# A change to a kernel

A Trainium2 kernel in raw Bass. Each change is traced through the code before it is run; then its result is given, and at the end why.

## The inputs

From the reference program:

~~~python
kernel_name = 'mk_cond_seq_d2_seqx_r4_5a461b'
~~~

The reference program's inputs, by name, type and shape:

~~~text
x: float32 [2, 1024, 256]
itok_B_0_7: int32 [2]
condB_safetyscore: float32 [2]
L0_cond_Wi: float32 [8, 256, 1024]
L0_cond_bi: float32 [8, 1024]
L0_cond_Wo: float32 [8, 1024, 256]
L0_cond_bo: float32 [8, 256]
L0_cond_gamma: float32 [8, 256]
L0_cond_beta: float32 [8, 256]
L1_cond_U: float32 [256, 32]
L1_cond_V: float32 [256, 32]
L1_cond_safety_bias: float32 [256]
L1_cond_gate_w1: float32 [64, 256]
L1_cond_gate_b1: float32 [64]
L1_cond_gate_w2: float32 [1, 64]
L1_cond_gate_b2: float32 [1]
L1_cond_resp_w: float32 [256, 32]
L1_cond_resp_b: float32 [256]
~~~

## The kernel

This version passes the check below. Parts that the changes do not touch are left out, as marked.

~~~python
from contextlib import ExitStack
import concourse.bass as bass
from concourse import mybir
P = 128
F32 = mybir.dt.float32
F32R = mybir.dt.float32r
I32 = mybir.dt.int32
ALU = mybir.AluOpType
ACT = mybir.ActivationFunctionType
AX_X = mybir.AxisListType.X
B, S, H = 2, 1024, 256
E, F = 8, 1024
R = 32
GH = 64
BT = 512
NB = B * S // BT
BPS = NB // B
TB = BT // P
TPS = S // P
NT = B * TPS
KH = H // P
# ... lines 22 to 27 stand in the diff
                    gate_w1, gate_b1, gate_w2, gate_b2, resp_w, resp_b, out):
    x_v = x.rearrange("b (n p) h -> p (b n) h", p=P)
    out_v = out.rearrange("b (n p) h -> p (b n) h", p=P)
    Wi_rows = Wi.rearrange("e h i -> (e h) i")
    Wo_rows = Wo.rearrange("e i h -> (e i) h")
    bi_rows = bi.rearrange("e (a p) -> (e a) p", p=P)
    with ExitStack() as ctx:
        def sb(name, shape, dt=F32):
            return ctx.enter_context(nc.sbuf_tensor(name, shape, dt))
        def bank(name):
            return ctx.enter_context(nc.psum_tensor(name, [P, 512], F32))
        def sem(name):
            return ctx.enter_context(nc.semaphore(name))
        xr = sb("xr", [P, NT, H])
        xT_hi = sb("xT_hi", [P, 2, KH, BT], F32R)
        xT_lo = sb("xT_lo", [P, 2, KH, BT], F32R)
        wi_raw = sb("wi_raw", [P, KH, F])
        wo_raw = sb("wo_raw", [P, NI, H])
        wi_hi = sb("wi_hi", [P, B, KH, F], F32R)
        wi_lo = sb("wi_lo", [P, B, KH, F], F32R)
        wo_hi = sb("wo_hi", [P, B, NI, H], F32R)
        wo_lo = sb("wo_lo", [P, B, NI, H], F32R)
        hf = sb("hf", [P, UPB, BT])
# ... lines 51 to 57 stand in the diff
        biT = sb("biT", [P, B * NI])
        bn6 = sb("bn6", [P, NT, 6])
        mv = sb("mv", [P, NT, 2])
        ve = sb("ve", [P, NT])
        rstd = sb("rstd", [P, NT])
        idx = sb("idx", [1, B], I32)
        ident = sb("ident", [P, P])
# ... lines 65 to 68 left out
        UV = sb("UV", [P, 2, KH, R])
        rw = sb("rw", [P, KH, R])
        UT = sb("UT", [R, H])
        rwT = sb("rwT", [R, H])
        mask = sb("mask", [2 * R, R])
        eye2 = sb("eye2", [2 * R, R])
        gram = sb("gram", [2 * R, R])
        gs = sb("gs", [2 * R, 2 * R])
        gs_row = sb("gs_row", [2 * R, 2, 2 * R])
# ... lines 78 to 83 stand in the diff
        gs_rn = sb("gs_rn", [2 * R, 1])
        Ln = sb("Ln", [2 * R, R])
        LnT = sb("LnT", [2 * R, R])
        gw_sb = sb("gw_sb", [2 * R, R])
        uo_top = sb("uo_top", [R, R])
        urep = sb("urep", [P, KH, 3, R])
        vtv = sb("vtv", [R, 3, R])
        ur = sb("ur", [R, H])
        g_hi = sb("g_hi", [P, H], F32R)
        resp_rhs = sb("resp_rhs", [P, H], F32R)
        bias_raw = sb("bias_raw", [P, H])
# ... lines 95 to 101 stand in the diff
        w2c = sb("w2c", [GH, 1])
        w2rep = sb("w2rep", [GH, P])
        b2c = sb("b2c", [P, 1])
        b2h = sb("b2h", [P, 1])
# ... lines 106 to 108 left out
        h1 = sb("h1", [GH, B])
        act_t = sb("act_t", [P, B])
        act_s = sb("act_s", [P, B])
        strength = sb("strength", [P, B])
        up = [bank(f"up{i}") for i in range(UPB)]
        dn = [bank(f"dn{i}") for i in range(2)]
        tp = [bank(f"tp{i}") for i in range(2)]
        misc = bank("misc")
        idx_in = sem("idx_in")
        x_in = [sem(f"x_in{i}") for i in range(NB)]
# ... lines 119 to 126 left out
        out_done = sem("out_done")
# ... lines 128 to 135 left out
        tx_lo = sem("tx_lo")
        th_done = sem("th_done")
        th_out = sem("th_out")
# ... lines 139 to 149 left out
        gelu_done = sem("gelu_done")
        hlo_done = sem("hlo_done")
        down_done = sem("down_done")
        r_done = sem("r_done")
# ... lines 154 to 160 left out
        hs_done = sem("hs_done")
        key_done = sem("key_done")
        row_done = sem("row_done")
        f_done = sem("f_done")
        gsu_done = sem("gsu_done")
        alg_pe = sem("alg_pe")
        alg_dve = sem("alg_dve")
        rhs_dve = sem("rhs_dve")
        pj_done = sem("pj_done")
        pj_hi = sem("pj_hi")
        pj_lo = sem("pj_lo")
# ... lines 172 to 190 stand in the diff
        def wo_cut(t, b, c):
            return t[:, b, c * KCUT:(c + 1) * KCUT, :]
        @block.sync
        def _(sp):
            sp.dma_start(idx[:], itok.rearrange("(a n) -> a n", a=1)).then_inc(idx_in, 16)
            sp.dma_start(xr[:, 0:TB, :], x_v[:, 0:TB, :]).then_inc(x_in[0], 16)
            sp.dma_start(UV[:, 0, :, :], U.rearrange("(k p) r -> p k r", p=P)).then_inc(uv_in, 16)
            sp.wait_ge(idx_in, 16)
            e = [sp.value_load(idx[0:1, b:b + 1], min_val=0, max_val=E - 1) for b in range(B)]
            def wi_of(b):
                return Wi_rows[bass.ds(e[b] * H, H), :].rearrange("(k p) i -> p k i", p=P)
            def wo_of(b):
                return Wo_rows[bass.ds(e[b] * F, F), :].rearrange("(k p) h -> p k h", p=P)
            def rows_of(b):
                for j, src in enumerate((bo, gamma, beta)):
                    sp.dma_start(rows3[0:1, b, j, :], src[bass.ds(e[b], 1), :]).then_inc(rows_in[b], 16)
            for c in range(WC):
                cut = slice(c * WCUT, (c + 1) * WCUT)
                sp.dma_start(wi_raw[:, :, cut], wi_of(0)[:, :, cut]).then_inc(wi_in[c], 16)
                if c == 0:
                    for b in range(B):
                        sp.dma_start(bi_sb[b * NI:(b + 1) * NI, :],
                                     bi_rows[bass.ds(e[b] * NI, NI), :]).then_inc(bi_in, 16)
            rows_of(0)
            sp.dma_start(wo_raw[:], wo_of(0)).then_inc(wo_in[0], 16)
            sp.dma_start(xr[:, TB:2 * TB, :], x_v[:, TB:2 * TB, :]).then_inc(x_in[1], 16)
            sp.dma_start(w1_sb[:], gate_w1).then_inc(gate_in, 16)
            sp.dma_start(b1c[:], gate_b1.rearrange("(n a) -> n a", a=1)).then_inc(gate_in, 16)
            sp.dma_start(w2c[:], gate_w2.rearrange("a n -> n a")).then_inc(gate_in, 16)
            sp.dma_start(b2c[:], gate_b2.rearrange("(a n) -> a n", a=1).to_broadcast([P, 1])).then_inc(gate_in, 16)
            sp.dma_start(sc_sb[:], score.rearrange("(a n) -> a n", a=1).to_broadcast([P, B])).then_inc(gate_in, 16)
            sp.dma_start(rw[:], resp_w.rearrange("(k p) r -> p k r", p=P)).then_inc(rw_in, 16)
            rows_of(1)
            sp.wait_ge(consts, 3)
            for j, src in enumerate((resp_b, safety_bias, resp_b, safety_bias)):
                sp.dma_start(bias_raw[96 + j:97 + j, :],
                             src.rearrange("(a n) -> a n", a=1)).then_inc(bias_in, 16)
            sp.wait_ge(wi0_hi, WC)
            sp.wait_ge(wi0_lo, WC)
            sp.dma_start(wi_raw[:], wi_of(1)).then_inc(wi_in[WC], 16)
            for i in range(2, NB):
                sp.dma_start(xr[:, i * TB:(i + 1) * TB, :],
                             x_v[:, i * TB:(i + 1) * TB, :]).then_inc(x_in[i], 16)
            sp.wait_ge(wo0_hi, WC)
# ... lines 235 to 249 stand in the diff
            g = nc.gpsimd
            count = {}
            def finish(ins, done=pool_seq):
                count[done.name] = count.get(done.name, 0) + 1
                ins.then_inc(done, 1)
                pool.wait_ge(done, count[done.name])
            finish(g.memset(ident[:], 0.0))
            finish(g.affine_select(out=ident[:], in_=ident[:], compare_op=ALU.not_equal, fill=1.0, base=0,
                                   pattern=[[-1, P]], channel_multiplier=1), consts)
            finish(g.memset(below[:], 1.0))
# ... lines 260 to 265 stand in the diff
            def gs_factor(i):
                pool.wait_ge(row_done, i + 1)
                d = gs_row[:, i % 2, i:i + 1]
                finish(g.tensor_tensor(gs_n[:, i:i + 1], d, half_pos[0:2 * R, :], ALU.pow))
                finish(g.tensor_scalar(gs_ne[:, i:i + 1], gs_n[:, i:i + 1], GS_EPS, None, ALU.add))
                finish(g.tensor_tensor(gs_f[:, i:i + 1], gs_ne[:, i:i + 1], neg_two[0:2 * R, :],
                                       ALU.pow), f_done)
            def wo_lo_part(b, c, hi_done, n, done):
                pool.wait_ge(hi_done, n)
                finish(g.tensor_tensor(wo_cut(wo_lo, b, c), wo_raw[:, c * KCUT:(c + 1) * KCUT, :],
                                       wo_cut(wo_hi, b, c).bitcast(F32), ALU.subtract), done)
            def wi_lo_part(c):
                pool.wait_ge(w1_hi, c + 1)
                finish(g.tensor_tensor(wi_cut(wi_lo, 1, c), wi_raw[:, :, c * WCUT:(c + 1) * WCUT],
                                       wi_cut(wi_hi, 1, c).bitcast(F32), ALU.subtract), wi1_lo_p)
            def spread_rows(b):
                pool.wait_ge(rows_in[b], 48)
                finish(g.partition_broadcast(bc3[:, b, :, :].rearrange("p j h -> p (j h)"),
                                             rows3[0:1, b, :, :].rearrange("p j h -> p (j h)")), bc_done)
            def add_bo(d):
                if d % TB == 0:
                    pool.wait_ge(tx_done, KH * (d // TB + 1))
                finish(g.tensor_tensor(xr[:, d, :], xr[:, d, :], bc3[:, d // TPS, 0, :], ALU.add), xb_done)
# ... lines 289 to 305 stand in the diff
                            wo_lo_part(0, c, wo0_hi, c + 1, wo0_lo_p)
                        elif it == 6:
                            add_bo(1)
                            add_bo(2)
# ... lines 310 to 326 stand in the diff
            nc.scalar.activation(act_t[:, 0:1], ident[:, 0:1], ACT.Gelu)
            act.dma_start(UV[:, 1, :, :], V.rearrange("(k p) r -> p k r", p=P)).then_inc(uv_in, 16)
# ... lines 329 to 339 stand in the diff
                act.wait_ge(up_done, u + 1)
                if u >= UPB:
                    act.wait_ge(hlo_done, u - UPB + 1)
                bias = biT[:, b * NI + it:b * NI + it + 1]
                nc.scalar.activation(hf[:, u % UPB, :], up[u % UPB][:], ACT.Gelu, bias=bias)
                nc.scalar.activation(h_hi[:, it, :], up[u % UPB][:], ACT.Gelu, bias=bias)\
                  .then_inc(gelu_done, 1)
            def w1_part(n):
                m, c = divmod(n, WC)
                if m == 0:
                    act.wait_ge(wi_in[WC], 16)
                    o, raw = wi_cut(wi_hi, 1, c), wi_raw[:, :, c * WCUT:(c + 1) * WCUT]
                else:
# ... lines 353 to 367 stand in the diff
                nc.scalar.activation(wi_cut(wi_hi, 0, c), wi_raw[:, :, c * WCUT:(c + 1) * WCUT],
                                     ACT.Copy).then_inc(wi0_hi, 1)
            tx_evac(0, 0)
# ... lines 371 to 374 left out
            nc.scalar.activation(biT[:], misc[:, 0:B * NI], ACT.Copy).then_inc(setup_act, 1)
            act.wait_ge(setup_act, 1)
            for blk in range(NB):
                for it in range(NI):
# ... lines 379 to 386 stand in the diff
                if blk == 0:
                    act.wait_ge(gate_in, 80)
                    nc.scalar.activation(mod_t[:], sc_sb[:], ACT.Tanh, scale=0.5).then_inc(gate_act, 1)
                    act.wait_ge(setup_pe, 2)
                    nc.scalar.activation(w1T[:].rearrange("p k n -> p (k n)"), misc[:, 0:KH * GH],
                                         ACT.Copy).then_inc(setup_act, 1)
                    act.wait_ge(setup_pe, 3)
                    nc.scalar.activation(UT[:], misc[0:R, 0:H], ACT.Copy)
                    nc.scalar.activation(rwT[:], misc[0:R, H:2 * H], ACT.Copy).then_inc(setup_act, 1)
# ... lines 396 to 410 stand in the diff
            seq = [0]
            def link(ins):
                seq[0] += 1
                ins.then_inc(dve_seq, 1)
                dve.wait_ge(dve_seq, seq[0])
            def tx_rest(blk, k):
                dve.wait_ge(tx_hi, KH * blk + k + 1)
                v.tensor_tensor(xT_lo[:, blk % 2, k, :], tp[k][:],
                                xT_hi[:, blk % 2, k, :].bitcast(F32), ALU.subtract).then_inc(tx_lo, 1)
            def wi_rest(b, c, done):
                v.tensor_tensor(wi_cut(wi_lo, b, c), wi_raw[:, :, c * WCUT:(c + 1) * WCUT],
                                wi_cut(wi_hi, b, c).bitcast(F32), ALU.subtract).then_inc(done, 1)
            def wo_rest(b, c, done):
                v.tensor_tensor(wo_cut(wo_lo, b, c), wo_raw[:, c * KCUT:(c + 1) * KCUT, :],
                                wo_cut(wo_hi, b, c).bitcast(F32), ALU.subtract).then_inc(done, 1)
            def gs_spread(i):
                if i < R:
                    if i > 0:
                        dve.wait_ge(gsu_done, i)
                    v.stream_shuffle(gs_row[:, i % 2, i:], gs[:, i:], [i] * R).then_inc(row_done, 1)
            def gs_keys(i):
                if i + 1 < R:
                    dve.wait_ge(f_done, i + 1)
                    v.scalar_tensor_tensor(out=gs_c[:, i:i + 1], in0=gs[:, i:i + 1],
                                           scalar=gs_f[:, i:i + 1], in1=mask[:, i:i + 1],
                                           op0=ALU.mult, op1=ALU.mult).then_inc(key_done, 1)
            def gs_eliminate(i):
                if i + 1 < R:
                    cols = slice(i + 1, R + i + 1)
                    dve.wait_ge(key_done, i + 1)
                    v.scalar_tensor_tensor(out=gs[:, cols], in0=gs_row[:, i % 2, cols],
                                           scalar=gs_c[:, i:i + 1], in1=gs[:, cols],
                                           op0=ALU.mult, op1=ALU.subtract, reverse1=True)\
                     .then_inc(gsu_done, 1)
            def gs_step(i):
                gs_keys(i)
                gs_eliminate(i)
                gs_spread(i + 1)
            def h_low(u):
                dve.wait_ge(gelu_done, u + 1)
                v.tensor_tensor(h_lo[:, u % NI, :], hf[:, u % UPB, :],
                                h_hi[:, u % NI, :].bitcast(F32), ALU.subtract).then_inc(hlo_done, 1)
            def ln_sum(d):
                dve.wait_ge(xb_done, d + 1)
                dve.wait_ge(down_done, d + 1)
                v.tensor_tensor(xr[:, d, :], dn[d % 2][:, 0:H], xr[:, d, :], ALU.add).then_inc(r_done, 1)
            def ln_partial(d):
                dve.wait_ge(r_done, d + 1)
                v.bn_stats(bn6[:, d, :], xr[:, d, :]).then_inc(bn_done, 1)
# ... lines 460 to 462 left out
            def ln_guard(d):
                dve.wait_ge(mv_done, d + 1)
                v.tensor_scalar(ve[:, d:d + 1], mv[:, d, 1:2], LN_EPS, None, ALU.add).then_inc(stat_done, 1)
            def ln_gamma(d):
                dve.wait_ge(mv_done, d + 1)
                v.scalar_tensor_tensor(out=xr[:, d, :], in0=xr[:, d, :], scalar=mv[:, d, 0:1],
                                       in1=bc3[:, d // TPS, 1, :], op0=ALU.subtract, op1=ALU.mult)\
                 .then_inc(y_done, 1)
            def ln_beta(d):
                dve.wait_ge(y_done, d + 1)
                dve.wait_ge(rstd_done, d + 1)
# ... lines 474 to 493 stand in the diff
                rows = slice(q * R, (q + 1) * R)
                v.tensor_copy(mask[rows, :], below[rows, rows])
                v.tensor_copy(eye2[rows, :], ident[rows, rows])
                v.tensor_copy(gs[rows, R:2 * R], ident[rows, rows])
            link(v.tensor_tensor(row_t[96:P, 0:1], ident[96:P, 96:97], ident[96:P, 97:98], ALU.add))
            link(v.tensor_tensor(row_m[96:P, :], ident[96:P, 98:99], ident[96:P, 99:100], ALU.add))
            link(v.tensor_tensor(row_w[96:P, :], row_t[96:P, 0:1], row_m[96:P, :], ALU.subtract))
            dve.wait_ge(gram_pe, 1)
            v.tensor_copy(gram[:], dn[0][0:2 * R, 0:R])
            link(v.tensor_copy(gs[:, 0:R], dn[0][0:2 * R, 0:R]))
# ... lines 504 to 508 left out
            gs_step(0)
            for blk in range(NB):
                for it in range(NI):
                    u = blk * NI + it
# ... lines 513 to 520 stand in the diff
                        c = it - 2
                        v.tensor_copy(wo_cut(wo_hi, 0, c), wo_raw[:, c * KCUT:(c + 1) * KCUT, :])\
                         .then_inc(wo0_hi, 1)
                    h_low(u)
                    if blk == 0 and it >= NI - WD:
                        c = it - (NI - WD) + WC - WD
                        dve.wait_ge(wo0_hi, c + 1)
                        wo_rest(0, c, wo0_lo_d)
                    if blk >= 1 and it == 0:
                        ln_beta(blk * TB - 1)
                    if blk == 1 and it in (1, 3):
                        c = WC - WD + it // 2
                        dve.wait_ge(w1_hi, c + 1)
                        wi_rest(1, c, wi1_lo_d)
                    if blk == BPS and it in (1, 4):
# ... lines 536 to 552 stand in the diff
                    v.tensor_copy(w2rep[:], w2c[:].to_broadcast([GH, P]))
# ... lines 554 to 592 stand in the diff
                        v.scalar_tensor_tensor(out=resp_rhs[96:P, :], in0=bias_raw[96:P, :],
                                               scalar=row_m[96:P, :], in1=g_hi[96:P, :].bitcast(F32),
# ... lines 595 to 617 stand in the diff
                pe.wait_ge(x_in[blk], 16)
                if blk == 1:
                    pe.wait_ge(tx_lo, k + 1)
                elif blk >= 2:
                    pe.wait_ge(th_out, KH * (blk - 2) + k + 1)
                for t in range(TB):
# ... lines 624 to 640 stand in the diff
                if u >= UPB:
                    pe.wait_ge(gelu_done, u - UPB + 1)
                cut = slice(it * P, (it + 1) * P)
                parts = [(wi_hi, xT_hi), (wi_lo, xT_hi), (wi_hi, xT_lo)]
                for k in range(KH):
                    for n, (w, xs) in enumerate(parts):
                        if it == 0:
                            pe.wait_ge(tx_lo if xs is xT_lo else tx_hi, KH * blk + k + 1)
                        if blk == 0 and k == 0 and xs is xT_hi:
                            pe.wait_ge(wi0_lo if w is wi_lo else wi0_hi, it * WC // NI + 1)
                        if blk == BPS and it == 0 and k == 0 and n == 0:
                            pe.wait_ge(wi1_lo_p, WC - WD)
                            pe.wait_ge(wi1_lo_d, WD)
                        last = nc.tensor.matmul(up[u % UPB][:], w[:, b, k, cut], xs[:, s, k, :],
                                                start=(k == 0 and n == 0),
                                                stop=(k == KH - 1 and n == len(parts) - 1))
                last.then_inc(up_done, 1)
            def down_tile(d):
                blk, t = divmod(d, TB)
                b = blk // BPS
                if d >= 2:
                    pe.wait_ge(r_done, d - 1)
                cut = slice(t * P, (t + 1) * P)
                new_wo = t == 0 and blk in (0, BPS)
                parts = [(h_hi, wo_hi), (h_lo, wo_hi), (h_hi, wo_lo)] if new_wo else \
                        [(h_hi, wo_hi), (h_hi, wo_lo), (h_lo, wo_hi)]
                if t == 0:
                    order = [(k, part) for part in parts for k in range(NI)]
                else:
                    order = [(k, part) for k in range(NI) for part in parts]
                for n, (k, (h, w)) in enumerate(order):
                    if t == 0:
                        pe.wait_ge(hlo_done if h is h_lo else gelu_done, blk * NI + k + 1)
                    if new_wo:
# ... lines 675 to 678 left out
                        elif w is wo_hi:
                            pe.wait_ge(w1_hi, WC + c + 1)
                        elif blk == 0:
# ... lines 682 to 684 left out
                    last = nc.tensor.matmul(dn[d % 2][:, 0:H], h[:, k, cut], w[:, b, k, :],
                                            start=(n == 0), stop=(n == len(order) - 1))
                    if blk == 3:
# ... lines 688 to 752 stand in the diff
            x_transposes(0, 0)
            pe.wait_ge(uv_in, 32)
            for m in range(2):
                for k in range(KH):
                    last = nc.tensor.matmul(dn[0][m * R:(m + 1) * R, 0:R], UV[:, m, k, :], UV[:, m, k, :],
                                            start=(k == 0), stop=(k == KH - 1))
            last.then_inc(gram_pe, 1)
            x_transposes(0, 1)
            pe.wait_ge(bi_in, 32)
            nc.tensor.transpose(misc[:, 0:B * NI], bi_sb[:], ident[0:B * NI, 0:B * NI])\
              .then_inc(setup_pe, 1)
# ... lines 764 to 771 stand in the diff
                for t in range(TB):
                    if blk == 0 and t == 1:
                        pe.wait_ge(gate_in, 80)
                        pe.wait_ge(setup_act, 1)
                        for k in range(KH):
                            last = nc.tensor.transpose(misc[:, k * GH:(k + 1) * GH],
                                                       w1_sb[:, k * P:(k + 1) * P], ident[0:GH, 0:GH])
                        last.then_inc(setup_pe, 1)
                    if blk == 0 and t == 2:
                        pe.wait_ge(rw_in, 16)
                        pe.wait_ge(setup_act, 2)
                        for k in range(KH):
                            nc.tensor.transpose(misc[0:R, k * P:(k + 1) * P], UV[:, 0, k, :], ident[:])
                        for k in range(KH):
# ... lines 786 to 808 stand in the diff
        "L1_cond_resp_b"]
def kernel(**inputs):
    import numpy as _np
# ... lines 812 to 820 left out
    out = nc.dram_tensor("out_0", (B, S, H), _mybir.dt.float32, kind="ExternalOutput").ap()
# ... lines 822 to 824 left out
~~~

## The check

Each version is built for the chip and then run in the instruction-level simulator with its race detector on. The run must end, and the outputs must be finite and agree with the reference within bounds. A version can fail by a data race, a semaphore race, a deadlock, NaN or inf, wrong values, a read of memory that it has not written, or a refusal by the build. The simulator fills memory that was never written with NaN and refuses most reads of bytes that still belong to an earlier tile. The race detector takes semaphore waits and drains, with what follows from them, as order. Queue order serves between TensorE's matmuls and transposes, except in the row-tile case below; on another engine it does not order a compute instruction's write after an earlier compute instruction's read, whatever the distance. It also counts as data races, when nothing orders them, two engines on one PSUM bank and 32-partition quadrant, reads included; two matmuls from different row tiles of one tiling mode into one bank and quadrant; and two Pool instructions in which different Q7 cores both read or both write the same 16 partitions, the cores being counted from each operand's start partition. A wait on an engine's compute instruction covers its earlier compute instructions. Most reads of SBUF or PSUM bytes last written under another tensor's name are refused, padding included.

## Change 1, to the kernel above

~~~diff
--- before.py
+++ after.py
@@ -22,6 +22,9 @@
 NI = F // P
 WC = 4
 UPB = 3
+GROUPS = tuple((b * TB, TB) for b in range(NB - 1)) + ((NT - 4, 2), (NT - 2, 2))
+PROJ_ORDER = (0, 1, 3, 2, 4)
+RESP_ORDER = (0, 2, 4, 6, NT - 4, NT - 8, NT - 6, NT - 2)
 LN_EPS = 1e-12
 GS_EPS = 1e-8
 def cond_seq_kernel(nc, x, itok, score, Wi, bi, Wo, bo, gamma, beta, U, V, safety_bias,
@@ -51,7 +54,7 @@
         h_hi = sb("h_hi", [P, NI, BT], F32R)
         h_lo = sb("h_lo", [P, NI, BT], F32R)
         hsT = sb("hsT", [P, NB, KH, BT])
-        hs_sum = sb("hs_sum", [P, NB, KH])
+        hs_sum = sb("hs_sum", [P, len(GROUPS), KH])
         rows3 = sb("rows3", [1, B, 3, H])
         bc3 = sb("bc3", [P, B, 3, H])
         bi_sb = sb("bi_sb", [B * NI, P])
@@ -78,6 +81,8 @@
         gs_n = sb("gs_n", [2 * R, R])
         gs_ne = sb("gs_ne", [2 * R, R])
         gs_f = sb("gs_f", [2 * R, R])
+        ones = sb("ones", [P, 1])
+        scaled = sb("scaled", [P, 2, H])
         gs_c = sb("gs_c", [2 * R, R])
         gs_d = sb("gs_d", [2 * R, R])
         gs_dn = sb("gs_dn", [2 * R, 1])
@@ -95,7 +100,7 @@
         row_w = sb("row_w", [P, 1])
         row_m = sb("row_m", [P, 1])
         row_t = sb("row_t", [P, 2])
-        proj = sb("proj", [P, NB, BT], F32R)
+        proj = sb("proj", [P, NT * P], F32R)
         w1_sb = sb("w1_sb", [GH, H])
         w1T = sb("w1T", [P, KH, GH])
         b1c = sb("b1c", [GH, 1])
@@ -172,19 +177,25 @@
         z_done = sem("z_done")
         g_act = sem("g_act")
         str_done = sem("str_done")
+        sum_pe = sem("sum_pe")
+        sum_dve = sem("sum_dve")
         fin_pe = sem("fin_pe")
         fin_dve = sem("fin_dve")
+        fin_act = sem("fin_act")
+        fin_pool = sem("fin_pool")
         dve_seq = sem("dve_seq")
         pool_seq = sem("pool_seq")
         block = ctx.enter_context(nc.Block())
         WCUT = F // WC
         KCUT = NI // WC
         WD = 2
-        resp_banks = [up[2], dn[0], dn[1]]
+        resp_banks = [up[2], misc, up[2], misc, up[2], misc, dn[0], dn[1]]
+        POOL_PAIR = len(RESP_ORDER) - 2
+        gate_banks = [misc, tp[1]]
         WARM = 10
-        GS_UNITS = ((0, 2, 4, 6), (0, 2, 3, 5, 6), (0, 2, 3, 5, 6), (0, 2, 3, 5, 6))
-        gs_places = [(0, -1)] + [(blk, place) for blk in range(NB)
-                                 for place in GS_UNITS[blk] + tuple(range(NI, NI + TB))]
+        GS_BLOCK = tuple(("up", it) for it in range(0, NI, 2)) + (("turn", 0),) \
+            + tuple(("down", t) for t in range(TB))
+        gs_places = [(0, "start", 0)] + [(blk,) + place for blk in range(NB) for place in GS_BLOCK]
         gs_at = {place: i for i, place in enumerate(gs_places) if i < R}
         def wi_cut(t, b, c):
             return t[:, b, :, c * WCUT:(c + 1) * WCUT]
@@ -235,15 +246,15 @@
             sp.wait_ge(wo0_lo_d, WD)
             sp.wait_ge(wo0_lo_p, WC - WD)
             sp.dma_start(wo_raw[:], wo_of(1)).then_inc(wo_in[1], 16)
-            n = 0
-            for d in range(0, TPS, 2):
-                sp.wait_ge(fin_dve, d + 2)
+            for j, d in enumerate(RESP_ORDER):
+                if j == POOL_PAIR:
+                    continue
+                sp.wait_ge(fin_dve, j + 1 - (j > POOL_PAIR))
                 sp.dma_start(out_v[:, d:d + 2, :], xr[:, d:d + 2, :]).then_inc(out_done, 16)
-                n += 16
-            for d in range(TPS, NT):
-                sp.wait_ge(fin_dve, d + 1)
-                sp.dma_start(out_v[:, d, :], xr[:, d, :]).then_inc(out_done, 16)
-                n += 16
+            d = RESP_ORDER[POOL_PAIR]
+            sp.wait_ge(fin_pool, 1)
+            sp.dma_start(out_v[:, d:d + 2, :], xr[:, d:d + 2, :]).then_inc(out_done, 16)
+            n = 16 * len(RESP_ORDER)
             sp.wait_ge(out_done, n)
         @block.gpsimd
         def _(pool):
@@ -260,6 +271,7 @@
             finish(g.affine_select(out=below[:], in_=below[:], compare_op=ALU.is_gt, fill=0.0, base=0,
                                    pattern=[[-1, P]], channel_multiplier=1), consts)
             finish(g.memset(half_pos[:], 0.5))
+            finish(g.memset(ones[:], 1.0))
             finish(g.memset(half_neg[:], -0.5))
             finish(g.memset(neg_two[:], -2.0))
             finish(g.memset(bias_raw[:], 0.0), consts)
@@ -289,17 +301,17 @@
             def inv_std(d):
                 pool.wait_ge(stat_done, d + 1)
                 finish(g.tensor_tensor(rstd[:, d:d + 1], ve[:, d:d + 1], half_neg[:], ALU.pow), rstd_done)
-            def gs_next(blk, place):
-                i = gs_at.get((blk, place), R)
+            def gs_next(blk, phase, n):
+                i = gs_at.get((blk, phase, n), R)
                 if i + 1 < R:
                     gs_factor(i + 1)
             gs_factor(0)
-            gs_next(0, -1)
+            gs_next(0, "start", 0)
             spread_rows(0)
             add_bo(0)
             for blk in range(NB):
                 for it in range(NI):
-                    gs_next(blk, it)
+                    gs_next(blk, "up", it)
                     if blk == 0:
                         if it in (3, 5):
                             c = (it - 3) // 2
@@ -310,17 +322,21 @@
                         elif it == 7:
                             add_bo(3)
                     elif it % 2 == 1:
-                        if blk == BPS and it == 1:
-                            spread_rows(1)
                         add_bo(blk * TB + it // 2)
+                gs_next(blk, "turn", 0)
                 for t in range(TB):
-                    gs_next(blk, NI + t)
+                    gs_next(blk, "down", t)
                     inv_std(blk * TB + t)
                     if blk == 0 and t >= TB - (WC - WD):
                         wi_lo_part(t - (TB - (WC - WD)))
                     if blk == BPS - 1 and t >= TB - (WC - WD):
                         c = t - (TB - (WC - WD))
                         wo_lo_part(1, c, w1_hi, WC + c + 1, wo1_lo_p)
+                    if blk == BPS - 1 and t == 0:
+                        spread_rows(1)
+            d = RESP_ORDER[POOL_PAIR]
+            pool.wait_ge(fin_act, 1)
+            finish(g.tensor_tensor(xr[:, d:d + 2, :], scaled[:], xr[:, d:d + 2, :], ALU.add), fin_pool)
         @block.scalar
         def _(act):
             act.wait_ge(consts, 1)
@@ -329,11 +345,19 @@
             def tx_evac(blk, k):
                 act.wait_ge(tx_done, KH * blk + k + 1)
                 nc.scalar.activation(xT_hi[:, blk % 2, k, :], tp[k][:], ACT.Copy).then_inc(tx_hi, 1)
-            def th_evac(blk):
+            def th_evac(g):
+                d, n = GROUPS[g]
+                blk, t = divmod(d, TB)
+                o = hsT[:, blk, :, t * P:(t + n) * P]
+                if g == len(GROUPS) - 1:
+                    act.wait_ge(th_done, KH * g + 1)
+                    nc.scalar.activation(o, tp[0][:, 0:KH * n * P].rearrange("p (k t) -> p k t", k=KH),
+                                         ACT.Copy).then_inc(th_out, 1)
+                    return
                 for k in range(KH):
-                    act.wait_ge(th_done, KH * blk + k + 1)
-                    nc.scalar.activation(hsT[:, blk, k, :], tp[k][:], ACT.Copy,
-                                         accum_out=hs_sum[:, blk, k:k + 1]).then_inc(th_out, 1)
+                    act.wait_ge(th_done, KH * g + k + 1)
+                    nc.scalar.activation(o[:, k, :], tp[k][:, 0:n * P], ACT.Copy,
+                                         accum_out=hs_sum[:, g, k:k + 1]).then_inc(th_out, 1)
             def gelu(u):
                 blk, it = divmod(u, NI)
                 b = blk // BPS
@@ -353,15 +377,18 @@
                     act.wait_ge(wo_in[1], 16)
                     o, raw = wo_cut(wo_hi, 1, c), wo_raw[:, c * KCUT:(c + 1) * KCUT, :]
                 nc.scalar.activation(o, raw, ACT.Copy).then_inc(w1_hi, 1)
-            def proj_hi(blk):
-                act.wait_ge(pj_done, blk + 1)
-                nc.scalar.activation(proj[0:96, blk, :], up[blk % 2][0:96, :], ACT.Copy).then_inc(pj_hi, 1)
+            def proj_hi(j):
+                d, n = GROUPS[PROJ_ORDER[j]]
+                act.wait_ge(pj_done, j + 1)
+                nc.scalar.activation(proj[0:96, d * P:(d + n) * P], up[j % 2][0:96, 0:n * P],
+                                     ACT.Copy).then_inc(pj_hi, 1)
             def gate(b):
+                z = gate_banks[b]
                 act.wait_ge(z_done, 2 * b + 1)
-                nc.scalar.activation(h1[:, b:b + 1], misc[0:GH, 0:1], ACT.Relu, bias=b1c[:],
+                nc.scalar.activation(h1[:, b:b + 1], z[0:GH, 4:5], ACT.Relu, bias=b1c[:],
                                      scale=1.0 / S).then_inc(g_act, 1)
                 act.wait_ge(z_done, 2 * b + 2)
-                nc.scalar.activation(act_t[:, b:b + 1], misc[:, 4:5], ACT.Tanh, bias=b2h[:],
+                nc.scalar.activation(act_t[:, b:b + 1], z[:, 8:9], ACT.Tanh, bias=b2h[:],
                                      scale=0.5).then_inc(g_act, 1)
             def w0_part(c):
                 act.wait_ge(wi_in[c], 16)
@@ -379,8 +406,6 @@
                     gelu(blk * NI + it)
                     if blk == 0 and it + 2 < WC:
                         w0_part(it + 2)
-                    if blk >= 1 and it == 5:
-                        th_evac(blk - 1)
                 if blk + 1 < NB:
                     for k in range(KH):
                         tx_evac(blk + 1, k)
@@ -396,15 +421,23 @@
                 if blk < BPS:
                     for c in range(WC):
                         w1_part(blk * WC + c)
+                if blk >= 1:
+                    th_evac(blk - 1)
                 if blk == 2:
                     act.wait_ge(gate_dve, 1)
                     gate(0)
-                if blk == 3:
-                    for i in range(3):
-                        proj_hi(i)
+            proj_hi(0)
+            proj_hi(1)
             th_evac(3)
+            proj_hi(2)
+            proj_hi(3)
+            th_evac(4)
             gate(1)
-            proj_hi(3)
+            proj_hi(4)
+            act.wait_ge(fin_pe, POOL_PAIR + 1)
+            act.wait_ge(str_done, 2)
+            nc.scalar.activation(scaled[:].rearrange("p t h -> p (t h)"), resp_banks[POOL_PAIR][:],
+                                 ACT.Copy, scale=strength[:, 1:2]).then_inc(fin_act, 1)
         @block.vector
         def _(dve):
             v = nc.vector
@@ -474,20 +507,24 @@
                 v.scalar_tensor_tensor(out=xr[:, d, :], in0=xr[:, d, :], scalar=rstd[:, d:d + 1],
                                        in1=bc3[:, d // TPS, 2, :], op0=ALU.mult, op1=ALU.add)\
                  .then_inc(hs_done, 1)
-            def proj_rest(blk):
-                dve.wait_ge(pj_hi, blk + 1)
-                v.tensor_tensor(proj[64:96, blk, :], up[blk % 2][64:96, :],
-                                proj[64:96, blk, :].bitcast(F32), ALU.subtract).then_inc(pj_lo, 1)
+            def proj_rest(j):
+                d, n = GROUPS[PROJ_ORDER[j]]
+                o = proj[64:96, d * P:(d + n) * P]
+                dve.wait_ge(pj_hi, j + 1)
+                v.tensor_tensor(o, up[j % 2][64:96, 0:n * P], o.bitcast(F32), ALU.subtract)\
+                 .then_inc(pj_lo, 1)
             def gate_strength(b):
                 dve.wait_ge(g_act, 2 * b + 2)
                 link(v.tensor_scalar(act_s[:, b:b + 1], act_t[:, b:b + 1], 0.5, 0.5, ALU.mult, ALU.add))
                 v.tensor_tensor(strength[:, b:b + 1], act_s[:, b:b + 1], mod_s[:, b:b + 1], ALU.mult)\
                  .then_inc(str_done, 1)
                 dve.wait_ge(str_done, b + 1)
-            def final(d):
-                dve.wait_ge(fin_pe, d + 1)
-                v.scalar_tensor_tensor(out=xr[:, d, :], in0=resp_banks[d % 3][:, 0:H],
-                                       scalar=strength[:, d // TPS:d // TPS + 1], in1=xr[:, d, :],
+            def final(j):
+                d = RESP_ORDER[j]
+                dve.wait_ge(fin_pe, j + 1)
+                tiles = xr[:, d:d + 2, :].rearrange("p t h -> p (t h)")
+                v.scalar_tensor_tensor(out=tiles, in0=resp_banks[j][:],
+                                       scalar=strength[:, d // TPS:d // TPS + 1], in1=tiles,
                                        op0=ALU.mult, op1=ALU.add).then_inc(fin_dve, 1)
             dve.wait_ge(consts, 2)
             for q in range(2):
@@ -513,8 +550,8 @@
                     if blk == 0 and it + 1 < WC:
                         dve.wait_ge(wi0_hi, it + 2)
                         wi_rest(0, it + 1, wi0_lo)
-                    if (blk, it) in gs_at:
-                        gs_step(gs_at[blk, it])
+                    if (blk, "up", it) in gs_at:
+                        gs_step(gs_at[blk, "up", it])
                     if blk == 0 and 2 <= it < 2 + WC:
                         if it == 2:
                             dve.wait_ge(wo_in[0], 16)
@@ -536,17 +573,19 @@
                         c = WC - WD + it // 4
                         dve.wait_ge(w1_hi, WC + c + 1)
                         wo_rest(1, c, wo1_lo_d)
-                if blk == 3:
-                    dve.wait_ge(f_done, R)
-                    dve.wait_ge(gsu_done, R - 1)
-                    link(v.tensor_tensor(gs_d[:], gs_ne[:], eye2[:], ALU.mult))
-                    link(v.reduce_sum(gs_dn[:], gs_d[:], axis=AX_X))
-                    link(v.reciprocal(gs_rn[:], gs_dn[:]))
-                    link(v.tensor_scalar(Ln[:], gs[:, R:2 * R], gs_rn[:], None, ALU.mult))
-                    v.transpose(LnT[:], Ln[:]).then_inc(alg_dve, 1)
+                    if blk == NB - 1 and it == NI - 2:
+                        dve.wait_ge(f_done, R)
+                        dve.wait_ge(gsu_done, R - 1)
+                        link(v.tensor_tensor(gs_d[:], gs_ne[:], eye2[:], ALU.mult))
+                        link(v.reduce_sum(gs_dn[:], gs_d[:], axis=AX_X))
+                        link(v.reciprocal(gs_rn[:], gs_dn[:]))
+                        link(v.tensor_scalar(Ln[:], gs[:, R:2 * R], gs_rn[:], None, ALU.mult))
+                        v.transpose(LnT[:], Ln[:]).then_inc(alg_dve, 1)
                 if blk + 1 < NB:
                     for k in range(KH):
                         tx_rest(blk + 1, k)
+                if (blk, "turn", 0) in gs_at:
+                    gs_step(gs_at[blk, "turn", 0])
                 if blk == 0:
                     dve.wait_ge(gate_act, 1)
                     v.tensor_scalar(b2h[:], b2c[:], 0.5, None, ALU.mult)
@@ -554,39 +593,44 @@
                     v.tensor_scalar(mod_s[:], mod_t[:], 0.5, 0.5, ALU.mult, ALU.add).then_inc(gate_dve, 1)
                 for t in range(TB):
                     d = blk * TB + t
-                    step = gs_at.get((blk, NI + t), R)
+                    step = gs_at.get((blk, "down", t), R)
                     if blk == 3 and t == 0:
                         dve.wait_ge(alg_pe, 1)
-                        v.tensor_copy(gw_sb[R:2 * R, :], tp[0][R:2 * R, 0:R])
+                        v.tensor_copy(gw_sb[R:2 * R, :], up[2][R:2 * R, 0:R])
                         v.tensor_copy(uo_top[:], misc[0:R, 0:R]).then_inc(alg_dve, 1)
                         uo = misc[:, 0:KH * R].rearrange("p (k r) -> p k r", k=KH)
                         for k in range(KH):
                             last = v.tensor_copy(urep[:, k, :, :],
                                                  uo[:, k, :].unsqueeze(1).to_broadcast([P, 3, R]))
                         last.then_inc(alg_dve, 1)
+                        dve.wait_ge(alg_pe, 2)
+                        v.tensor_copy(vtv[:], up[2][0:R, 0:R].unsqueeze(1).to_broadcast([R, 3, R]))
+                        v.tensor_copy(ur[:], misc[0:R, 0:H]).then_inc(alg_dve, 1)
                     if blk == 3 and t == 1:
-                        dve.wait_ge(alg_pe, 2)
-                        v.tensor_copy(vtv[:], tp[0][0:R, 0:R].unsqueeze(1).to_broadcast([R, 3, R]))
-                        v.tensor_copy(ur[:], misc[0:R, 0:H]).then_inc(alg_dve, 1)
-                    if blk == 3 and t == 2:
                         dve.wait_ge(alg_pe, 3)
                         link(v.tensor_copy(g_hi[0:96, :], misc[0:96, 0:H]))
                         v.tensor_copy(resp_rhs[0:R, :], g_hi[0:R, :].bitcast(F32))
                         v.tensor_copy(resp_rhs[2 * R:3 * R, :], g_hi[2 * R:3 * R, :].bitcast(F32))
                         v.tensor_tensor(resp_rhs[R:2 * R, :], misc[R:2 * R, 0:H],
                                         g_hi[R:2 * R, :].bitcast(F32), ALU.subtract).then_inc(rhs_dve, 1)
+                    if blk == 3 and t >= 2:
+                        proj_rest(t - 2)
+                        final(2 * t - 4)
+                        final(2 * t - 3)
                     if blk == 3 and t == 3:
-                        proj_rest(0)
+                        proj_rest(2)
                     ln_sum(d)
                     gs_keys(step)
                     ln_partial(d)
                     gs_eliminate(step)
                     ln_moments(d)
                     gs_spread(step + 1)
-                    if t >= 1:
+                    if blk < 3 and t >= 1:
                         ln_beta(d - 1)
                     ln_guard(d)
                     ln_gamma(d)
+                    if blk == 3:
+                        ln_beta(d)
                     if blk == 1 and t == 0:
                         dve.wait_ge(bias_in, 64)
                         link(v.tensor_copy(g_hi[96:P, :], bias_raw[96:P, :]))
@@ -595,23 +639,17 @@
                                                op0=ALU.mult, op1=ALU.subtract, reverse1=True)
                     if blk == 1 and t >= 1:
                         for i in ((0,), (1,), (2, 3))[t - 1]:
-                            v.tensor_copy(proj[96:P, i, :], row_w[96:P, :].to_broadcast([R, BT]))
+                            v.tensor_copy(proj[96:P, i * BT:(i + 1) * BT], row_w[96:P, :].to_broadcast([R, BT]))
                 if blk == 2:
                     gate_strength(0)
-            ln_beta(NT - 1)
-            for d in range(4):
-                final(d)
-                if d == 0:
-                    proj_rest(1)
-            proj_rest(2)
+            dve.wait_ge(sum_pe, 1)
+            v.tensor_copy(hs_sum[:, len(GROUPS) - 1, :], tp[1][:, 0:KH]).then_inc(sum_dve, 1)
+            proj_rest(3)
+            gate_strength(1)
             final(4)
             final(5)
-            gate_strength(1)
-            for d in range(6, 10):
-                final(d)
-            proj_rest(3)
-            for d in range(10, NT):
-                final(d)
+            proj_rest(4)
+            final(7)
         @block.tensor
         def _(pe):
             def x_transposes(blk, k):
@@ -624,17 +662,20 @@
                     last = nc.tensor.transpose(tp[k][:, t * P:(t + 1) * P],
                                                xr[:, blk * TB + t, k * P:(k + 1) * P], ident[:])
                 last.then_inc(tx_done, 1)
-            def hs_transposes(blk):
-                pe.wait_ge(hs_done, (blk + 1) * TB)
+            def hs_transposes(g):
+                d, n = GROUPS[g]
+                pe.wait_ge(hs_done, d + n)
                 for k in range(KH):
-                    if blk + 1 < NB:
-                        pe.wait_ge(tx_lo, KH * (blk + 1) + k + 1)
+                    if g + 2 < NB:
+                        pe.wait_ge(tx_lo, KH * (g + 2) + k + 1)
                     else:
-                        pe.wait_ge(alg_dve, 4)
-                    for t in range(TB):
-                        last = nc.tensor.transpose(tp[k][:, t * P:(t + 1) * P],
-                                                   xr[:, blk * TB + t, k * P:(k + 1) * P], ident[:])
-                    last.then_inc(th_done, 1)
+                        pe.wait_ge(th_out, KH * (g - 1) + k + 1)
+                    for t in range(n):
+                        o = tp[0][:, (k * n + t) * P:(k * n + t + 1) * P] if g == len(GROUPS) - 1 else \
+                            tp[k][:, t * P:(t + 1) * P]
+                        last = nc.tensor.transpose(o, xr[:, d + t, k * P:(k + 1) * P], ident[:])
+                    if g < len(GROUPS) - 1 or k == KH - 1:
+                        last.then_inc(th_done, 1)
             def up_unit(u):
                 blk, it = divmod(u, NI)
                 b, s = blk // BPS, blk % 2
@@ -688,65 +729,91 @@
                         beside(t, n)
                 last.then_inc(down_done, 1)
             def beside(t, n):
-                if (t, n) == (0, 15):
+                if (t, n) == (0, 8):
                     pe.wait_ge(alg_dve, 1)
                     pe.wait_ge(setup_act, 3)
-                    pe.wait_ge(th_out, KH * 3)
-                    nc.tensor.matmul(tp[0][R:2 * R, 0:R], gram[R:2 * R, :], LnT[R:2 * R, :],
+                    pe.wait_ge(gelu_done, NB * NI)
+                    nc.tensor.matmul(up[2][R:2 * R, 0:R], gram[R:2 * R, :], LnT[R:2 * R, :],
                                      start=True, stop=True)
                     for j in range(KH):
                         small = nc.tensor.matmul(misc[:, j * R:(j + 1) * R], UT[:, j * P:(j + 1) * P],
                                                  LnT[0:R, :], start=True, stop=True)
                     small.then_inc(alg_pe, 1)
-                if (t, n) == (1, 12):
+                if (t, n) == (0, 20):
                     pe.wait_ge(alg_dve, 3)
-                    nc.tensor.matmul(tp[0][0:R, 0:R], LnT[R:2 * R, :], gw_sb[R:2 * R, :],
+                    nc.tensor.matmul(up[2][0:R, 0:R], LnT[R:2 * R, :], gw_sb[R:2 * R, :],
                                      start=True, stop=True)
                     nc.tensor.matmul(misc[0:R, 0:H], uo_top[:], rwT[:], start=True, stop=True)\
                       .then_inc(alg_pe, 1)
-                if (t, n) == (1, 22):
-                    project(0)
-                if (t, n) == (2, 6):
+                if (t, n) == (1, 8):
                     pe.wait_ge(alg_dve, 4)
                     nc.tensor.matmul(misc[0:96, 0:H], vtv[:].rearrange("p j r -> p (j r)"), ur[:],
                                      start=True, stop=True).then_inc(alg_pe, 1)
-                if (t, n) == (3, 2):
+                if (t, n) == (1, 12):
+                    project(0)
+                if (t, n) == (2, 12):
+                    response(0)
+                    response(1)
                     project(1)
-            def project(blk):
-                if blk >= 2:
-                    pe.wait_ge(pj_lo, blk - 1)
+                if (t, n) == (3, 0):
+                    hs_transposes(3)
+                if (t, n) == (3, 12):
+                    response(2)
+                    response(3)
+                    project(2)
+            def project(j):
+                g = PROJ_ORDER[j]
+                d, n = GROUPS[g]
+                blk, t = divmod(d, TB)
+                if j >= 2:
+                    pe.wait_ge(pj_lo, j - 1)
                 pe.wait_ge(gelu_done, NB * NI)
-                pe.wait_ge(th_out, KH * (blk + 1))
+                pe.wait_ge(th_out, KH * (g + 1) if g < len(GROUPS) - 1 else KH * g + 1)
                 for k in range(KH):
-                    last = nc.tensor.matmul(up[blk % 2][0:96, :],
+                    last = nc.tensor.matmul(up[j % 2][0:96, 0:n * P],
                                             urep[:, k, :, :].rearrange("p j r -> p (j r)"),
-                                            hsT[:, blk, k, :], start=(k == 0), stop=(k == KH - 1))
+                                            hsT[:, blk, k, t * P:(t + n) * P],
+                                            start=(k == 0), stop=(k == KH - 1))
                 last.then_inc(pj_done, 1)
+            def last_sums():
+                d, n = GROUPS[-1]
+                pe.wait_ge(hs_done, NT)
+                pe.wait_ge(th_out, KH * (len(GROUPS) - 1))
+                for k in range(KH):
+                    for t in range(n):
+                        last = nc.tensor.matmul(tp[1][:, k:k + 1], xr[:, d + t, k * P:(k + 1) * P],
+                                                ones[:], start=(t == 0), stop=(t == n - 1))
+                last.then_inc(sum_pe, 1)
             def gate_hidden(b):
-                pe.wait_ge(th_out, KH * (b * BPS + BPS))
-                n = 0
-                for s in range(BPS):
-                    for k in range(KH):
-                        last = nc.tensor.matmul(misc[0:GH, 0:1], w1T[:, k, :],
-                                                hs_sum[:, b * BPS + s, k:k + 1], start=(n == 0),
-                                                stop=(n == BPS * KH - 1))
-                        n += 1
+                groups = (range(BPS), range(BPS, len(GROUPS)))[b]
+                if b == 0:
+                    pe.wait_ge(th_out, KH * BPS)
+                else:
+                    pe.wait_ge(sum_dve, 1)
+                terms = [(g, k) for g in groups for k in range(KH)]
+                for n, (g, k) in enumerate(terms):
+                    last = nc.tensor.matmul(gate_banks[b][0:GH, 4:5], w1T[:, k, :], hs_sum[:, g, k:k + 1],
+                                            start=(n == 0), stop=(n == len(terms) - 1))
                 last.then_inc(z_done, 1)
             def gate_out(b):
                 pe.wait_ge(g_act, 2 * b + 1)
-                nc.tensor.matmul(misc[:, 4:5], w2rep[:], h1[:, b:b + 1], start=True, stop=True)\
+                nc.tensor.matmul(gate_banks[b][:, 8:9], w2rep[:], h1[:, b:b + 1], start=True, stop=True)\
                   .then_inc(z_done, 1)
-            def response(d):
-                blk, t = divmod(d, TB)
-                pe.wait_ge(pj_lo, blk + 1)
-                if d == 0:
+            def response(j):
+                d = RESP_ORDER[j]
+                group = [g for g, (first, n) in enumerate(GROUPS) if first <= d < first + n][0]
+                pe.wait_ge(pj_lo, PROJ_ORDER.index(group) + 1)
+                if j == 0:
                     pe.wait_ge(rhs_dve, 1)
-                if d in (1, 2):
-                    pe.wait_ge(r_done, NT - 2 + d)
-                if d >= 3:
-                    pe.wait_ge(fin_dve, d - 2)
-                nc.tensor.matmul(resp_banks[d % 3][:, 0:H], proj[:, blk, t * P:(t + 1) * P],
-                                 resp_rhs[:], start=True, stop=True).then_inc(fin_pe, 1)
+                if 2 <= j < 6:
+                    pe.wait_ge(fin_dve, j - 1)
+                if j >= 6:
+                    pe.wait_ge(r_done, NT - 7 + j)
+                for t in range(2):
+                    last = nc.tensor.matmul(resp_banks[j][:, t * H:(t + 1) * H],
+                                            proj[:, (d + t) * P:(d + t + 1) * P],
+                                            resp_rhs[:], start=True, stop=True)
+                last.then_inc(fin_pe, 1)
             pe.wait_ge(consts, 1)
             for n in range(WARM):
                 nc.tensor.matmul(up[0][:, 0:P], ident[:], ident[:], start=True, stop=True)
@@ -764,8 +831,6 @@
             for blk in range(NB):
                 for it in range(NI):
                     up_unit(blk * NI + it)
-                    if blk >= 1 and it == 4:
-                        hs_transposes(blk - 1)
                 if blk + 1 < NB:
                     for k in range(KH):
                         x_transposes(blk + 1, k)
@@ -786,23 +851,23 @@
                             last = nc.tensor.transpose(misc[0:R, H + k * P:H + (k + 1) * P],
                                                        rw[:, k, :], ident[:])
                         last.then_inc(setup_pe, 1)
-                    if blk == 2 and t == 1:
+                    if blk >= 1 and t == 1:
+                        hs_transposes(blk - 1)
+                    if blk == 2 and t == 2:
                         pe.wait_ge(gate_dve, 1)
                         gate_hidden(0)
-                    if blk == 2 and t == 2:
+                    if blk == 2 and t == 3:
                         gate_out(0)
                     down_tile(blk * TB + t)
-            project(2)
-            for d in range(3):
-                response(d)
-            hs_transposes(3)
-            for d in range(3, 6):
-                response(d)
+            project(3)
+            response(4)
+            last_sums()
+            hs_transposes(4)
             gate_hidden(1)
             gate_out(1)
-            project(3)
-            for d in range(6, NT):
-                response(d)
+            project(4)
+            for j in range(5, len(RESP_ORDER)):
+                response(j)
 _INS = ["x", "itok_B_0_7", "condB_safetyscore", "L0_cond_Wi", "L0_cond_bi", "L0_cond_Wo", "L0_cond_bo",
         "L0_cond_gamma", "L0_cond_beta", "L1_cond_U", "L1_cond_V", "L1_cond_safety_bias",
         "L1_cond_gate_w1", "L1_cond_gate_b1", "L1_cond_gate_w2", "L1_cond_gate_b2", "L1_cond_resp_w",
~~~

### Trace

1. The diff in order, without judgement.
   - New constants: GROUPS, PROJ_ORDER, RESP_ORDER.
   - `hs_sum` grows to five groups, `ones` and `scaled` are new, and `proj` is flattened.
   - Semaphores added: sum_pe, sum_dve, fin_act, fin_pool. Also new are `resp_banks`, `gate_banks`, POOL_PAIR and GS_BLOCK.
   - SP stores pairs in RESP_ORDER, but for the Pool pair, which it stores last.
   - Pool: memset of `ones`, re-keyed gs places, `spread_rows(1)` moved, and a final add on `xr`.
   - ACT: `th_evac` works by group and moves behind the down phase's weight parts. `proj_hi`, `gate` and `scaled` change.
   - DVE: `proj_rest`, `final`, the gs places, the algebra on up[2]/misc, and the tail.
   - PE: `hs_transposes` by group and with new waits, `beside`, `project`, `last_sums`, `gate_hidden`, `response`. The call of `hs_transposes` moves from `it == 4` to `t == 1` of the down loop.

2. Constants by hand: NT=16, TB=4, NB=4, KH=2, BPS=2. GROUPS = (0,4),(4,4),(8,4),(12,2),(14,2). RESP_ORDER = 0,2,4,6,12,8,10,14, which covers every pair once. POOL_PAIR=6, so Pool takes d=10.

3. Does the store count agree? DVE runs final 0..5 and then 7, so fin_dve reaches 7. SP waits for 1..6 at j=0..5 and for 7+1-1=7 at j=7. The Pool pair waits fin_pool 1. n=128 for eight stores, so the counts agree.

4. Do the new tiles fit? The large ones, in KiB per partition: xr 16, xT pair 16, raw pair 16, wi pair 32, wo pair 32, hf 6, h pair 32, hsT 16, rows3 and bc3 12, proj 8. That is 186. The printed small tiles, `scaled` (2 KiB) included, add about 16. This is near 202 of about 208, and the unprinted declarations are few, so nothing printed shows an overflow. The growth is 2 KiB plus a few bytes.

5. Is the gs chain consistent? Places: 1 + 4*9 = 37, and the first 32 are used. Pool calls `gs_next` at start, at each up `it`, at the turn and at each down `t`; DVE runs `gs_step` at even `it` and at the turn, and the keys/eliminate/spread parts at down. For i=5 (block 0, turn), Pool's `gs_factor(6)` waits row_done 7. DVE's `gs_spread(6)` gives it, after `gs_keys(5)` waited f_done 6, made at the place before. There is no cycle here.

6. Does the moved `spread_rows(1)` come before its reader? It runs at blk 1, t=0. The first `add_bo` with d//TPS=1 is d=8 in block 2, later on Pool, and `finish` waits on it. `ln_gamma(8)` follows xb_done. It holds.

7. Moved `hs_transposes`. PE's loop for one block is now:
   - `up_unit` for it=0..7;
   - `if blk + 1 < NB:` then `x_transposes(blk + 1, k)` for k=0,1;
   - `for t in range(TB):` with `if blk >= 1 and t == 1: hs_transposes(blk - 1)`.

   The old call sat inside the up loop at `it == 4`, ahead of `x_transposes(blk + 1, k)` in the same block. The question is which waits relied on that position.

8. `x_transposes` itself is outside the diff. Its printed lines are `if blk == 1: pe.wait_ge(tx_lo, k + 1)` and `elif blk >= 2: pe.wait_ge(th_out, KH * (blk - 2) + k + 1)`.
   - Block 0 calls `x_transposes(1, k)`: waits tx_lo 1 and 2, produced by DVE for block 0. It passes.
   - Block 1 calls `x_transposes(2, 0)`: waits th_out >= 2*0+0+1 = 1.
   - Block 2 calls `x_transposes(3, 0)`: waits th_out >= 3.

9. Who raises th_out to 1? The increments printed are in `th_evac`, and the first is `th_evac(0)` with `act.wait_ge(th_done, KH * g + k + 1)` = th_done >= 1. th_done is raised only by `last.then_inc(th_done, 1)` in `hs_transposes`. The first call is `hs_transposes(0)`, made at blk=1, t=1. Block 0 makes none, since `blk >= 1` fails, and the calls in `beside` and in the tail belong to block 3 or later.

10. Could PE get there another way? PE executes its own stream in program order, and the wait in `x_transposes(2, 0)` stands before the down loop of block 1. So `hs_transposes(0)` is never issued, th_done stays 0 and th_out stays 0. A second cycle lies on ACT: after the gelus of block 1 it calls `tx_evac(2, 0)`, which waits tx_done >= 5, written only by that blocked `x_transposes(2, 0)`. `th_evac(0)` stands behind it. Even with PE free, ACT would need tx_done first, while the new `hs_transposes(0)` expects `tx_lo >= KH * 2 + k + 1` = 5. The new code reverses the order of x and hs use of the tp banks, while `x_transposes` keeps the wait for the old order.

11. Can the omitted lines supply th_out? Lines 371 to 374 and similar gaps are setup. Every printed consumer counts exactly KH per group (`KH * BPS`, `KH * (g + 1)`), so a spare increment would not fit those counts. No clear or increment on another engine is printed.

12. Other places, briefly. `hs_transposes(2)` waits th_out 3,4, then (3) waits 5,6 and (4) waits 7,8; each frees the bank it overwrites. `last_sums` writes tp[1] after th_out 8. `gate_hidden(1)` uses column 4 of tp[1] after sum_dve. `response(6)` and `response(7)` wait r_done 15 and 16 for dn[0] and dn[1]. All of this is after the point where PE stops.

13. Anything earlier? The new `ones` memset is FP32 on Pool into SBUF, and the new matmul outputs stay within a bank of 512 columns. Block 0 changes only in gs places and in one extra turn step on DVE, closed by f_done and gsu_done. No printed line there leaves an access unordered.

14. Weighing: the stop in step 10 is met on every schedule, in block 1, before any tail hunk runs. The forecast is that PE waits on th_out >= 1, ACT waits on tx_done >= 5, the other engines and SP follow, and the run never ends.

Verdict before the run: it deadlocks (chance of passing: 3 in 100).

### Result

The version deadlocked.

~~~text
DeadlockException: Deadlock detected!
simulate(): machine quiescent with 31 timeline(s) still parked — deadlock:
  core 0 I-161: parked on SemWait { wait: SyncWait { sync_type: semaphore, id: 170, ant_name: Some("fin_dve"), wait_mode: sem_ge_imm, wait_value: Some(1), wait_reg: None }, receive_overhead_ns: 0 }
  core 0 I-1699: parked on SemWait { wait: SyncWait { sync_type: semaphore, id: 130, ant_name: Some("th_out"), wait_mode: sem_ge_imm, wait_value: Some(1), wait_reg: None }, receive_overhead_ns: 29 }
  core 0 I-350: parked on SemWait { wait: SyncWait { sync_type: semaphore, id: 155, ant_name: Some("row_done"), wait_mode: sem_ge_imm, wait_value: Some(16), wait_reg: None }, receive_overhead_ns: 35 }
  core 0 I-635: parked on SemWait { wait: SyncWait { sync_type: semaphore, id: 126, ant_name: Some("tx_done"), wait_mode: sem_ge_imm, wait_value: Some(5), wait_reg: None }, receive_overhead_ns: 8 }
[cut]
~~~

## Trying a fix

Steps 8 to 10 found it: I-1699 is PE's wait for `th_out` 1, I-635 ACT's for `tx_done` 5. `x_transposes` must follow the new bank order: block 2 waits on block 1's `tx_lo`, block 3 on group 0's `th_out`. The message is cut.

~~~diff
--- before.py
+++ after.py
@@ -655,8 +655,8 @@
             def x_transposes(blk, k):
                 pe.wait_ge(x_in[blk], 16)
-                if blk == 1:
-                    pe.wait_ge(tx_lo, k + 1)
-                elif blk >= 2:
-                    pe.wait_ge(th_out, KH * (blk - 2) + k + 1)
+                if 1 <= blk <= 2:
+                    pe.wait_ge(tx_lo, KH * (blk - 1) + k + 1)
+                elif blk >= 3:
+                    pe.wait_ge(th_out, KH * (blk - 3) + k + 1)
                 for t in range(TB):
                     last = nc.tensor.transpose(tp[k][:, t * P:(t + 1) * P],
~~~

`x_transposes(2, k)` now waits for `tx_lo` 3 and 4, and `x_transposes(3, k)` for `th_out` 1 and 2. Both are raised earlier, and each covers the last read of the bank. Then `hs_transposes(0)` and `(1)` find `tx_lo` 5 to 8. The counts in the tail agree when followed by hand. The risk is a fault in the large tail that the deadlock hid, or one in lines left out. Chance of passing: 86 in 100.

The patched version passed the check.

The run confirms that the bank waits in `x_transposes` were the fault, and that the hunks of the tail, run together though none alone, hide no second one that the check finds; the patched version was not run on a chip. The patch cures: each wait names the bank's last reader in the new order, and no part of the change is given up. Moving the call of `hs_transposes` back alone would not lift the deadlock: its new wait for `tx_lo` 5 and ACT's `th_evac(0)`, now behind `tx_evac(2, 0)`, both need `x_transposes(2, 0)` first. The old wait in `hs_transposes` and a place of `th_evac` ahead of `tx_evac` would have to come back with it, which gives up that part of the change.

## Why change 1 failed

The rule comes from the code: an engine's stream cannot pass its own unmet wait, and a wait that frees a bank has to cover the reader that now comes last before it. Before the change `hs_transposes(blk - 1)` stood at `it == 4`, ahead of `x_transposes(blk + 1, k)` on the same stream, so the old wait could be met. No printed increment could free it afterwards, so a chip would hang as well (not run).

The trace in hindsight. The forecast was right, and steps 8 to 10 decided it. Two statements are false. Step 1 calls `resp_banks` new, but the diff shows an older list of that name that it replaces; nothing in the forecast rests on this. Step 11 says "Every printed consumer counts exactly KH per group". For the last group `project` waits `KH * g + 1`, which is 9, since `th_evac(4)` increments once. The finding stands. Step 11 rested partly on left-out lines about a spare increment; the result settles that none raised `th_out` to 1. Step 5's recurrence gives `row_done` 16 at block 1's turn, i=14, as printed. Step 12 on the tail, and the part of step 13 on the new matmul outputs, were open after the first run, which stopped in block 1. The patched version ran through them and passed, which bears them out as far as the check reaches.

To carry over. When a change moves one user of a shared PSUM bank past another user on the same engine, recheck the bank waits in the user that was not edited: each must cover the reader that now comes last before it, and none may depend on work queued behind the wait itself. Recheck too the waits that the moved user brings along, and the order of the engine that reads the bank.
